# A change to a kernel

A Trainium2 kernel in raw Bass for eight cores. Each change is traced through the code before it is run; then its result is given, and at the end why.

## The inputs

The reference program's inputs, by name, type and shape, before any split over the cores:

~~~text
L0_attn_x: float32 [2, 2048, 256]
L0_attn_wq: float32 [256, 256]
L0_attn_bq: float32 [256]
L0_attn_wu: float32 [256, 256]
L0_attn_bu: float32 [256]
L0_ffn_ln_gamma: float32 [256]
L0_ffn_ln_beta: float32 [256]
L0_ffn_fc1_q: int32 [256, 1024]
L0_ffn_fc1_scales: float32 [2, 1024]
L0_ffn_fc1_bias: float32 [1024]
L0_ffn_fc2_q: int32 [1024, 256]
L0_ffn_fc2_scales: float32 [8, 256]
L0_ffn_fc2_bias: float32 [256]
~~~

## The kernel

This version passes the check below. Parts that the changes do not touch are left out, as marked.

~~~python
from contextlib import ExitStack
import numpy as np
import concourse.bass as bass
import concourse.mybir as mybir
F32 = mybir.dt.float32
F32R = mybir.dt.float32r
I32 = mybir.dt.int32
ALU = mybir.AluOpType
ACT = mybir.ActivationFunctionType
AX = mybir.AxisListType
NCORES = 8
P = 128
EMB = 256
HD = 16
CH = EMB // HD
ROWS = 512
GROUPS = ROWS // P
EH = EMB // P
PLACES = CH // EH
F = 1024
FC = F // P
# ... lines 22 to 27 left out
QT = 512
QS = P * CH // QT
VW = 32
# ... lines 31 to 38 stand in the diff
HALVES = 2 * CHUNKS
NEWTON = 3
FC1_UNITS = [("fc1", f, k) for f in range(FC) for k in range(EH)]
FC2_UNITS = [("fc2", h, f) for h in range(EH) for f in range(FC)]
UNITS = [("keys", 1), ("keys", 2), ("turn_h", 0), ("turn_h", 1), ("turn_q", 0), ("turn_q", 1), ("keys", 3)]\
    + FC1_UNITS[:3] + [("tops",)] + FC1_UNITS[3:] + [("turn_x", 0), ("turn_x", 1)] + FC2_UNITS
# ... lines 45 to 55 left out
    places, unit, projected = {}, 0, 0
    for i, (halves, before, chunks, behind) in enumerate(STEPS):
# ... lines 58 to 75 left out
WEIGHED_BEFORE = {n: chunks.start for halves, _, chunks, _ in STEPS for n in halves}
for n in range(RING, HALVES):
    assert (n - RING) // 2 < WEIGHED_BEFORE[n]
def build_program():
    nc = bass.Bass("TRN2", target_bir_lowering=False, num_devices=NCORES)
# ... lines 81 to 94 stand in the diff
            return ctx.enter_context(nc.sbuf_tensor(name, shape, dt))
        def sem(name):
            return ctx.enter_context(nc.semaphore(name))
        with ExitStack() as early:
            w1_again = early.enter_context(nc.sbuf_tensor("w1_again", [P, EH * F], I32))
            w2_again = early.enter_context(nc.sbuf_tensor("w2_again", [P, FC * EMB], I32))
            w_lo = early.enter_context(nc.sbuf_tensor("w_lo", [P, FC * EMB], F32R))
            w1_int = early.enter_context(nc.sbuf_tensor("w1_int", [P, EH * F], I32))
            w2_int = early.enter_context(nc.sbuf_tensor("w2_int", [P, FC * EMB], I32))
            key_rows = early.enter_context(nc.sbuf_tensor("key_rows", [P, CH, 2 * COPIES, 2, HD], F32R))
            query_rows = early.enter_context(nc.sbuf_tensor("query_rows", [P, CH, 2, 2, HD], F32R))
            q0_hi = early.enter_context(nc.sbuf_tensor("q0_hi", [P, CH, HD], F32R))
            q0_lo = early.enter_context(nc.sbuf_tensor("q0_lo", [P, CH, HD], F32R))
        ring = sb("ring", [P, RING, 2 * QT])
        y_hi = sb("y_hi", [P, FC, ROWS], F32R)
        y_lo = sb("y_lo", [P, FC, ROWS], F32R)
        keys = sb("keys", [P, GROUPS, CH, P], F32R)
# ... lines 112 to 118 stand in the diff
        hT = sb("hT", [P, EH, ROWS])
        hT_hi = sb("hT_hi", [P, EH, ROWS], F32R)
        hT_lo = sb("hT_lo", [P, EH, ROWS], F32R)
        wq_sb = sb("wq_sb", [P, EH, EMB])
        wu_sb = sb("wu_sb", [P, EH, EMB])
# ... lines 124 to 129 stand in the diff
        own_diag = sb("own_diag", [P, LATER, P])
        q_sq = sb("q_sq", [P, GROUPS, EMB])
        y_tanh_sb = sb("y_tanh_sb", [P, 2, ROWS])
        y_sb = sb("y_sb", [P, 2, ROWS])
        y_pre = sb("y_pre", [P, 3, ROWS])
        u = sb("u", [P, EH, ROWS])
# ... lines 136 to 138 left out
        ones = sb("ones", [P, P])
# ... lines 140 to 142 left out
        ln_mv = sb("ln_mv", [P, GROUPS, 2])
        ln_half = sb("ln_half", [P, 2 * GROUPS])
        ln_rstd = sb("ln_rstd", [P, 2 * GROUPS])
# ... lines 146 to 156 left out
        res = sb("res", [P, 2, EH, P])
        acc_T = sb("acc_T", [P, QT])
        attn = sb("attn", [P, EH, P])
# ... lines 160 to 166 stand in the diff
        half_max = q_hi[:, 0, 0, :].bitcast(F32).rearrange("p (t h) -> p t h", h=2)
        row_max = q_hi[:, 0, 1, 0:CHUNKS].bitcast(F32)
# ... lines 169 to 171 left out
        gate = hn[:, :, :].rearrange("p g e -> p (g e)").rearrange("p (h n) -> p h n", h=EH)
# ... lines 173 to 178 left out
        bq_c, bu_c, gamma_c, beta_c, b2_c = (column(EH) for _ in range(5))
# ... lines 180 to 182 left out
        scores_ps = ctx.enter_context(nc.psum_tensor("scores", [P, SCORE_SLOTS * 2 * QT], F32))
        accs_ps = ctx.enter_context(nc.psum_tensor("accs", [P, 2 * QT], F32))
# ... lines 185 to 192 stand in the diff
        bq_loaded = sem("bq_loaded")
        ident_ready = sem("ident_ready")
        ones_ready = sem("ones_ready")
        ones_r_ready = sem("ones_r_ready")
        value_ones_ready = sem("value_ones_ready")
        x0_cols_loaded = sem("x0_cols_loaded")
# ... lines 199 to 204 stand in the diff
        first_centred = sem("first_centred")
        centred = sem("centred")
        ln_step = [sem("ln_first_step"), sem("ln_rest_step")]
        xn_ready = sem("xn_ready")
        hn_ready = sem("hn_ready")
        q_rows_ready = sem("q_rows_ready")
        q0_hi_ready = sem("q0_hi_ready")
        q0_lo_ready = sem("q0_lo_ready")
        key_hi_spread = [sem("key_hi_first_spread"), sem("key_hi_rest_spread")]
        key_lo_spread = [sem("key_lo_first_spread"), sem("key_lo_rest_spread")]
        query_hi_spread = sem("query_hi_spread")
# ... lines 216 to 222 stand in the diff
        stacked = [None] + [sem(f"stacked{g}") for g in range(1, GROUPS)]
        q_sq_ready = sem("q_sq_ready")
        values_ready = sem("values_ready")
# ... lines 226 to 271 left out
        def rows_of(g):
            return slice(g * P, (g + 1) * P)
# ... lines 274 to 281 left out
        def s_place(g, h):
            return acc_ps[g % 2][:, h * P:(h + 1) * P] if g < GROUPS - 1 else bank[h][:, 0:P]
# ... lines 284 to 290 stand in the diff
        def spread_queries(part, half):
            return query_rows[:, half * CH // 2:(half + 1) * CH // 2, part, :, :]
        def row_part(part, which):
            n = which.stop - which.start
# ... lines 295 to 304 stand in the diff
            sp.dma_start(wu_sb[:, :, :], wu_t).then_inc(late_loaded, 16)
            def stack(g, part, key_place, query_place):
                flat = part[:, g - 1, :, :].bitcast(F32)
                for copy in range(COPIES):
                    for place in key_place:
                        start = copy * K_ROWS + place * HD
                        sp.dma_start(keys[start:start + HD, g, :, :].bitcast(F32)
# ... lines 312 to 317 left out
            for g in range(1, GROUPS):
                sp.wait_ge(q_hi_ready, 1 if g < LATER else 2)
                stack(g, q_hi, (0, 2), (0, 1))
                sp.wait_ge(q_lo_ready, 1 if g < LATER else 2)
                stack(g, q_lo, (1, 3), (2, 3))
            def store(again):
                for g in range(GROUPS):
                    if g < GROUPS - 1:
                        sp.wait_ge(res_ready, again * (GROUPS - 1) + g + 1)
                    else:
                        sp.wait_ge(last_res_ready, EH * (again + 1))
# ... lines 329 to 335 left out
            sp.wait_ge(wide_ready, 1)
# ... lines 337 to 339 left out
            with sp.If(is_wide):
                sp.dma_start(w1_again[:, :], fc1_q).then_inc(w_loaded[0], 16)
                sp.dma_start(w2_again[:, :], fc2_q).then_inc(w_loaded[1], 16)
                sp.wait_ge(neg_ready, 2)
# ... lines 344 to 346 left out
                for b in range(2):
                    sp.wait_ge(stored[b], 2 * 16 * GROUPS // 2)
        @block.gpsimd
        def _(pool):
            pool.memset(ones[:, :], 1.0).then_inc(ones_ready, 1)
# ... lines 352 to 356 left out
            pool.memset(values[:, :, :, HD:VW], 1.0).then_inc(value_ones_ready, 1)
            pool.wait_ge(ones_ready, 1)
            pool.tensor_scalar(ones_r[:, :], ones[0:2, :], 1.0, 0.0, ALU.mult, ALU.add).then_inc(ones_r_ready, 1)
            def square(g):
                pool.wait_ge(values_ready, g + 1)
                pool.tensor_tensor(q_sq[:, g, :].rearrange("p (c d) -> p c d", d=HD), values[:, g, :, 0:HD],
                                   values[:, g, :, 0:HD], ALU.mult).then_inc(q_sq_ready, 1)
            def round_weights(n):
                pool.wait_ge(w_loaded[n], 16)
                pool.tensor_scalar((w1_hi, w2_hi)[n][:, :], (w1_int, w2_int)[n][:, :], -128.0, 1.0,
                                   ALU.add, ALU.mult).then_inc(w_hi_ready, 1)
            pool.wait_ge(q0_hi_ready, 1)
            for half in range(2):
                pool.tensor_scalar(spread_queries(0, half), q0_hi[:, half * CH // 2:(half + 1) * CH // 2, :].bitcast(F32).unsqueeze(2)
                                   .to_broadcast([P, CH // 2, 2, HD]), 1.0, 0.0, ALU.mult, ALU.add).then_inc(query_hi_spread, 1)
            pool.wait_ge(own_diag_ready, 1)
# ... lines 373 to 384 stand in the diff
                                 q_rows[:, g, :].rearrange("p (h d c) -> p h c d", h=EH, d=HD)).then_inc(values_ready, 1)
                square(g)
            for h in range(EH):
                pool.wait_ge(side_free, side_count(0, ("turn_h", h)))
                pool.tensor_scalar(hT_hi[:, h, :], hT[:, h, :], 1.0, 0.0, ALU.mult, ALU.add).then_inc(hT_hi_ready, 1)
# ... lines 390 to 396 stand in the diff
                    n = again * FC + f
                    pool.wait_ge(y_ready, n + 1)
                    pool.tensor_scalar(y_hi[:, f, :], y[f % 2], 1.0, 0.0, ALU.mult, ALU.add).then_inc(y_hi_ready, 1)
                    pool.wait_ge(y_hi_ready, n + 1)
                    pool.tensor_tensor(y_lo[:, f, :], y[f % 2], y_hi[:, f, :].bitcast(F32), ALU.subtract)\
# ... lines 402 to 410 left out
            def finish(again):
                for g in range(GROUPS - 1):
# ... lines 413 to 415 left out
                        pool.wait_ge(stored[g % 2], 16 * (again * 2 + g // 2))
# ... lines 417 to 423 stand in the diff
            pool.wait_ge(x_cols_loaded, 16)
# ... lines 425 to 428 left out
            with pool.If(is_wide):
                feed_forward(1)
                pool.wait_ge(gate_ready, 2 * GROUPS)
# ... lines 432 to 445 stand in the diff
            act.activation(q_sq[:, 0, :].rearrange("p (c d) -> p c d", d=HD), values[:, 0, :, 0:HD], ACT.Square)\
                .then_inc(q_sq_ready, 1)
            act.wait_ge(q0_lo_ready, 1)
            for half in range(2):
                act.activation(spread_queries(1, half), q0_lo[:, half * CH // 2:(half + 1) * CH // 2, :].bitcast(F32).unsqueeze(2)
# ... lines 451 to 459 stand in the diff
                if n >= 2:
# ... lines 461 to 489 left out
        @block.vector
# ... lines 491 to 496 stand in the diff
                dve.tensor_scalar(ln_rstd[:, part].bitcast(I32), ln_half[:, part].bitcast(I32), 1, None,
                                  ALU.logical_shift_right).then_inc(step, 1)
                yield
                dve.wait_ge(step, count + 1)
                dve.tensor_scalar(ln_rstd[:, part].bitcast(I32), ln_rstd[:, part].bitcast(I32), -1.0,
                                  RSQRT_GUESS, ALU.mult, ALU.add).then_inc(step, 1)
                yield
                count += 2
                for _ in range(NEWTON):
                    dve.wait_ge(step, count)
                    if last - first == 1:
                        dve.scalar_tensor_tensor(out=ln_tmp[:, part], in0=ln_rstd[:, part], scalar=ln_half[:, part],
                                                 in1=ln_rstd[:, part], op0=ALU.mult, op1=ALU.mult).then_inc(step, 1)
                        yield
                        count += 1
                    else:
                        dve.tensor_tensor(ln_tmp[:, part], ln_rstd[:, part], ln_rstd[:, part], ALU.mult).then_inc(step, 1)
                        yield
                        dve.wait_ge(step, count + 1)
                        dve.tensor_tensor(ln_tmp[:, part], ln_tmp[:, part], ln_half[:, part], ALU.mult).then_inc(step, 1)
                        yield
                        count += 2
                    dve.wait_ge(step, count)
                    dve.scalar_tensor_tensor(out=ln_rstd[:, part], in0=ln_tmp[:, part], scalar=1.5,
                                             in1=ln_rstd[:, part], op0=ALU.add, op1=ALU.mult).then_inc(step, 1)
                    yield
# ... lines 523 to 537 stand in the diff
                dve.wait_ge(x_loaded[0], 16)
                dve.bn_stats(stats[:, 0, :], x_in[:, 0, :]).then_inc(step, 1)
                dve.wait_ge(step, 1)
                dve.bn_aggr(ln_mv[:, 0, :], stats[:, 0, :]).then_inc(step, 1)
                dve.wait_ge(step, 2)
                dve.tensor_scalar(ln_half[:, 0:1], ln_mv[:, 0, 1:2], EPS, -0.5, ALU.add, ALU.mult).then_inc(step, 1)
                for _ in inverse_deviation(step, 3, 0, 1):
# ... lines 545 to 552 stand in the diff
                    dve.wait_ge(step, g)
# ... lines 554 to 559 stand in the diff
                dve.wait_ge(raw_saved, 1)
                for g in range(1, 3):
                    centre(g, q_rows[:, g, :])
                    yield
                dve.tensor_scalar(ln_half[:, 1:GROUPS], ln_mv[:, 1:GROUPS, 1], EPS, -0.5, ALU.add, ALU.mult).then_inc(step, 1)
                yield
                dve.tensor_scalar(ln_half[:, GROUPS:2 * GROUPS], ln_mv[:, :, 1], -0.5 * (1.0 + EPS), -0.5 * EPS * EPS,
                                  ALU.mult, ALU.add).then_inc(step, 1)
                yield
                yield from inverse_deviation(step, 2 * LATER + 2, 1, 2 * GROUPS)
                dve.wait_ge(step, 2 * LATER + 2 + 2 + 3 * NEWTON)
                for g in range(1, GROUPS):
# ... lines 572 to 577 stand in the diff
                dve.tensor_reduce(length2[:, g, :], q_sq[:, g, :].rearrange("p (c d) -> p c d", d=HD), AX.X, ALU.add)\
                    .then_inc(length2_ready, 1)
            def own_tops(first, last):
                dve.wait_ge(length2_ready, last)
                dve.tensor_reduce(own_top[:, first:last], length2[:, first:last, :], AX.X, ALU.max).then_inc(own_top_ready, 1)
                dve.wait_ge(own_top_ready, min(first, 1) + 1)
# ... lines 584 to 586 left out
            def head_shifts(first, last, source):
                dve.tensor_reduce(head_top[:, first:last], source.rearrange("p (g n) -> p g n", n=P), AX.X, ALU.max)\
                    .then_inc(head_top_ready, 1)
                dve.wait_ge(head_top_ready, min(first, 1) + 1)
                dve.tensor_scalar(shift[:, first:last], head_top[:, first:last], -SCALE, None, ALU.mult)\
# ... lines 592 to 605 stand in the diff
                .then_inc(q0_lo_ready, 1)
            dve.wait_ge(q0_lo_ready, 1)
# ... lines 608 to 610 left out
            own_tops(0, 1)
            dve.wait_ge(key_bank_turned, 1)
# ... lines 613 to 622 stand in the diff
            def save_keys0(i):
                dve.wait_ge(side_in_psum, side_count(0, ("keys", i)))
# ... lines 625 to 628 left out
            def split_q(i):
                unit, first, last = ("turn_q", i), (0, 2)[i], (2, 3)[i]
                part = bank_of(0, unit)[:, 0:(last - first) * EMB].rearrange("p (g h n) -> p g h n", h=EH, n=P)
                dve.wait_ge(side_in_psum, side_count(0, unit))
                dve.tensor_copy(q_hi[:, first:last, :, :], part).then_inc(q_hi_ready, 1)
# ... lines 634 to 638 left out
            def halve_scales():
                dve.wait_ge(cols_loaded, 16)
                dve.tensor_scalar(b2_half[:, :], b2_c, 0.5, None, ALU.mult).then_inc(halves_ready, 1)
                dve.tensor_scalar(s2_quarter[:, :, :].rearrange("p h f -> p (h f)"), s2_c, 0.25, None, ALU.mult)\
                    .then_inc(halves_ready, 1)
            def turn_x(h):
# ... lines 645 to 647 left out
                dve.tensor_scalar(x_half[:, h, :], bank_of(0, unit), b2_half[:, h:h + 1], None, ALU.add).then_inc(side_free, 1)
            def turn_h(h):
                unit = ("turn_h", h)
                dve.wait_ge(side_in_psum, side_count(0, unit))
                dve.tensor_scalar(hT[:, h, :], bank_of(0, unit), gamma_c[:, h:h + 1], beta_c[:, h:h + 1],
                                  ALU.mult, ALU.add).then_inc(side_free, 1)
# ... lines 654 to 689 left out
            def normalise(again, g):
# ... lines 691 to 705 left out
                for k in range(EH):
                    mine = slice(k * blocks, (k + 1) * blocks)
                    dve.wait_ge(rden_ready, EH * n + k + 1)
                    dve.tensor_tensor(attn[:, k, :].rearrange("p (s m d) -> p s m d", m=2, d=HD),
                                      tokens[:, mine, 0:HD].rearrange("p (m s) d -> p s m d", m=2),
                                      rden[:, mine].rearrange("p (m s) -> p s m", m=2).unsqueeze(3)
                                      .to_broadcast([P, blocks // 2, 2, HD]), ALU.mult).then_inc(attn_ready, 1)
                if n:
                    dve.wait_ge(s_in_psum, EH * n)
                for k in range(EH):
                    dve.wait_ge(attn_ready, EH * n + k + 1)
                    dve.transpose(attn_T[:, k, :], attn[:, k, :]).then_inc(attn_T_ready, 1)
            def save_s(again, g):
# ... lines 719 to 726 left out
                for h in range(EH):
                    dve.wait_ge(s_in_psum, EH * n + h + 1)
                    s_part, bias = s_place(g, h), bu_c[:, h:h + 1]
                    if g < GROUPS - 1:
                        dve.tensor_scalar(s_cols[:, g, h, :], s_part, bias, None, ALU.add).then_inc(s_saved, 1)
                    else:
                        dve.scalar_tensor_tensor(out=s_cols[:, g, h, :], in0=s_part, scalar=bias, in1=gate[:, h, rows_of(g)],
                                                 op0=ALU.add, op1=ALU.mult).then_inc(s_saved, 1)
# ... lines 735 to 741 stand in the diff
                    dve.wait_ge(w_hi_ready, part + 1)
                    dve.tensor_reduce(w_top[:, part:part + 1], (w1_hi, w2_hi)[part][:, :].bitcast(F32), AX.X, ALU.max,
# ... lines 744 to 748 left out
                dve.tensor_scalar(excess[:, 0:2], w_top[:, :], 1.0 / EXACT_INTEGER, None, ALU.mult).then_inc(excess_ready, 1)
# ... lines 750 to 753 left out
            def side(unit):
# ... lines 755 to 772 left out
                if unit in FC1_UNITS[EH + 1::EH]:
                    hidden(0, which[0] - 1)
# ... lines 775 to 783 stand in the diff
                    own_tops(1, GROUPS)
                if unit == ("fc2", 1, 0):
# ... lines 786 to 811 left out
            dve.tensor_reduce(excess_all[:, :], acc_ps[0][0:1, 0:P], AX.X, ALU.max).then_inc(excess_ready, 1)
# ... lines 813 to 817 left out
            with dve.If(is_wide):
# ... lines 819 to 844 left out
                dve.tensor_scalar(neg_hi[:, :], score_ps[2][0:CHUNKS, 0:P], -1.0, None, ALU.mult).then_inc(neg_ready, 1)
                dve.tensor_scalar(neg[:, :], score_ps[2][0:CHUNKS, 0:P], -1.0, None, ALU.mult).then_inc(row_max_turned, 1)
                dve.wait_ge(row_max_turned, 2)
                dve.wait_ge(neg_ready, 1)
                dve.tensor_tensor(neg_lo[:, :], neg[:, :], neg_hi[:, :].bitcast(F32), ALU.subtract).then_inc(neg_ready, 1)
# ... lines 850 to 853 left out
        def _(pe):
            def turn_q(g, place):
                for h in range(EH):
                    mm = pe.transpose(place[:, h * P:(h + 1) * P], q_rows[:, g, h * P:(h + 1) * P], ident[:, :])
                return mm
            def keep_warm(place, times):
                for _ in range(times):
                    pe.matmul(place[:, 0:P], ones[:, :], ones[:, :], start=True, stop=True)
            def turn_queries0(i):
                for c in range(4 * i, 4 * i + 4):
                    mm = pe.transpose(query_bank[i][:, (c % 4) * P:(c % 4 + 1) * P], query_rows[:, 2 * c:2 * c + 2, :, :, :]
                                      .bitcast(F32).rearrange("p c l r d -> p (c l r d)"), ident[:, :])
                mm.then_inc(query_bank_turned, 1)
            def turn_keys0(i):
                for t in range(4 * i, 4 * i + 4):
                    mm = pe.transpose(key_bank[i][:, (t % 4) * P:(t % 4 + 1) * P], key_rows[:, t, :, :, :].bitcast(F32)
                                      .rearrange("p r l d -> p (r l d)"), ident[:, :])
                return mm
            def head_tops(first, last, place):
                mm = pe.matmul(place, ones[:, :], own_diag[:, 0:last - first, :].rearrange("p g n -> p (g n)"),
                               start=True, stop=True)
# ... lines 875 to 892 stand in the diff
            pe.wait_ge(ident_ready, 2)
# ... lines 894 to 900 left out
            head_tops(0, 1, top0_ps).then_inc(tops_in_psum, 1)
# ... lines 902 to 904 left out
            def side(again, unit):
                n = INDEX[unit]
                place = acc_ps[1 if again else (HEAD_OF_SIDE[n] + 1) % 2]
                done = side_count(again, unit)
# ... lines 909 to 914 left out
                def side_is_free():
                    if done > 1:
                        pe.wait_ge(side_free, done - 1)
# ... lines 918 to 923 left out
                if kind == "keys":
# ... lines 925 to 929 left out
                    mm = turn_keys0(which[0])
                elif kind == "turn_q":
# ... lines 932 to 934 left out
                    for i, g in enumerate(groups):
                        mm = turn_q(g, place[:, i * EMB:(i + 1) * EMB])
                elif kind in ("turn_h", "turn_x"):
# ... lines 938 to 940 left out
                    for g in range(GROUPS):
                        mm = pe.transpose(place[:, g * P:(g + 1) * P], rows[:, g, h * P:(h + 1) * P], ident[:, :])
                elif kind == "tops":
                    pe.wait_ge(own_diag_ready, GROUPS)
                    side_is_free()
                    mm = head_tops(1, GROUPS, place[:, 0:LATER * P])
                elif kind == "fc1":
# ... lines 948 to 953 left out
                    for i, (w, lo) in enumerate(zip(w1, parts)):
                        mm = pe.matmul(place, w[:, k * F + f * P:k * F + (f + 1) * P], (hT_hi, hT_lo)[lo][:, k, :],
                                       start=(i == 0), stop=(i == len(parts) - 1))
                else:
# ... lines 958 to 963 left out
                    for i, (w, lo) in enumerate(zip(w2, parts)):
                        mm = pe.matmul(place, w[:, f * EMB + h * P:f * EMB + (h + 1) * P], (y_hi, y_lo)[lo][:, f, :],
                                       start=(i == 0), stop=(i == len(parts) - 1))
                mm.then_inc(side_in_psum, 1)
            def score(target, t, h, shifted):
                g, c = divmod(t, CH)
                for b in range(COPIES):
                    half = slice(b * K_ROWS, (b + 1) * K_ROWS)
                    mm = pe.matmul(target[:, b * QT:(b + 1) * QT], keys[half, g, c, :],
                                   queries[half, g, 4 * h:4 * h + 4, :].rearrange("p c n -> p (c n)"),
                                   start=True, stop=not shifted)
                if shifted:
                    for b in range(COPIES):
                        mm = pe.matmul(target[:, b * QT:(b + 1) * QT], ones_r[:, :], shift_rows(g)[:, b, 4 * h:4 * h + 4, :],
                                       start=False, stop=True)
                return mm
            def score_half(again, n):
                t, h = divmod(n, 2)
                g, c = divmod(t, CH)
                if not again and g == 0:
# ... lines 984 to 990 stand in the diff
                    pe.wait_ge(stacked[g], 16 * STACKS)
                if n >= SCORE_SLOTS:
                    pe.wait_ge(exped, again * HALVES + n - SCORE_SLOTS + 1)
                score(score_ps[n % SCORE_SLOTS], t, h, again).then_inc(scored, 1)
            def weigh(again, t):
                g, c = divmod(t, CH)
                if c == 0:
                    if not again:
                        pe.wait_ge(values_ready, g + 1)
                        if g == 0:
                            pe.wait_ge(value_ones_ready, 1)
                            pe.wait_ge(raw_saved, 1)
# ... lines 1003 to 1007 left out
                for q in range(QS):
                    mm = pe.matmul(acc_ps[g % 2][q * VW:(q + 1) * VW, :], values[:, g, c, :],
                                   ring[:, (2 * t + q // 2) % RING, q % 2 * QT:(q % 2 + 1) * QT], start=(c == 0), stop=(c == CH - 1),
                                   skip_group_check=True)
                if c == CH - 1:
                    mm.then_inc(pv_done, 1)
            def project(again, g):
                pe.wait_ge(late_loaded, 16)
                n = group_count(again, g)
                if g < GROUPS - 1:
# ... lines 1018 to 1020 left out
                    for h in range(EH):
                        for k in range(EH):
                            mm = pe.matmul(s_place(g, h), wu_sb[:, k, h * P:(h + 1) * P], attn_T[:, k, :],
                                           start=(k == 0), stop=(k == EH - 1))
                    mm.then_inc(s_in_psum, EH)
                else:
                    for k in range(EH):
                        pe.wait_ge(attn_T_ready, EH * n + k + 1)
                        for h in range(EH):
                            mm = pe.matmul(s_place(g, h), wu_sb[:, k, h * P:(h + 1) * P], attn_T[:, k, :],
                                           start=(k == 0), stop=(k == EH - 1))
                            if k == EH - 1:
                                mm.then_inc(s_in_psum, 1)
# ... lines 1034 to 1039 left out
                        side(again, what)
            def attention(again):
# ... lines 1042 to 1047 stand in the diff
                    side_at(again, i, True)
                if not again:
                    pe.wait_ge(side_free, SIDE)
# ... lines 1051 to 1057 stand in the diff
            is_wide = pe.value_load(wide[0:1, 0:1])
            with pe.If(is_wide):
                pe.wait_ge(s_saved, EH * GROUPS)
                pe.wait_ge(w_lo_ready, 1)
                for unit in FC1_UNITS:
# ... lines 1063 to 1066 left out
                for t in range(CHUNKS):
                    for h in range(2):
                        if t:
                            pe.wait_ge(rowmax_reduced, 2 * t + h - 1)
                        score(score_ps[h], t, h, False).then_inc(rowmax_scored, 1)
                pe.wait_ge(row_max_ready, 1)
                pe.transpose(score_ps[2][0:CHUNKS, 0:P], row_max[:, :], ident[:, :]).then_inc(row_max_turned, 1)
# ... lines 1074 to 1078 left out
def kernel(L0_attn_x, L0_attn_wq, L0_attn_bq, L0_attn_wu, L0_attn_bu, L0_ffn_ln_gamma, L0_ffn_ln_beta,
# ... lines 1080 to 1083 left out
    def by_place(a):
        a = np.asarray(a)
        return a.reshape(a.shape[:-1] + (EH, PLACES, HD)).swapaxes(-1, -2).reshape(a.shape)
    shape = L0_attn_x.shape
    x = np.asarray(L0_attn_x).reshape(NCORES, ROWS, EMB)
    wq_t = by_place(np.asarray(L0_attn_wq).T).reshape(EH, P, EMB).transpose(1, 0, 2)
    wu_t = np.asarray(L0_attn_wu).T.reshape(EH, 2, EH, 2, HD, EMB).transpose(1, 0, 3, 4, 2, 5).reshape(P, EH, EMB)
    fc1_q = np.asarray(L0_ffn_fc1_q).reshape(EH, P, F).transpose(1, 0, 2).reshape(P, EH * F)
    fc2_q = np.asarray(L0_ffn_fc2_q).reshape(FC, P, EMB).transpose(1, 0, 2).reshape(P, FC * EMB)
    s1 = np.asarray(L0_ffn_fc1_scales).reshape(EH, FC, P).transpose(2, 1, 0).reshape(P, FC * EH)
    s2 = np.asarray(L0_ffn_fc2_scales).reshape(FC, EH, P).transpose(2, 1, 0).reshape(P, EH * FC)
# ... lines 1095 to 1106 stand in the diff
    return np.ascontiguousarray(np.concatenate(rows, axis=0).reshape(shape))
~~~

## The check

Each version is built for the chip and then run in the instruction-level simulator with its race detector on. The run must end, and the outputs must be finite and agree with the reference within bounds. A version can fail by a data race, a semaphore race, a deadlock, NaN or inf, wrong values, a read of memory that it has not written, or a refusal by the build. The simulator fills memory that was never written with NaN and refuses most reads of bytes that still belong to an earlier tile.

## Change 1, to the kernel above

~~~diff
--- before.py
+++ after.py
@@ -31,8 +31,8 @@
 K_ROWS = 4 * HD
 COPIES = P // K_ROWS
 LATER = GROUPS - 1
-WARM = (9, 18)
-REST_STEPS = (2, 7)
+WARM = (8, 7, 18)
+REST_STEPS = (22, 7)
 RING = 6
 SCORE_SLOTS = 3
 CHUNKS = GROUPS * CH
@@ -81,14 +81,14 @@
     def dram(name, shape, dt=F32, kind="ExternalInput"):
         return nc.dram_tensor(name, shape, dt, kind=kind).ap()
     n_columns = 5 * EH + FC + FC * EH + EH * FC
-    x_rows = dram("x_rows", [GROUPS, P, EMB])
-    x_cols = dram("x_cols", [EH, P, ROWS])
+    x_rows = dram("x_rows", [P, GROUPS, EMB])
+    x_cols = dram("x_cols", [P, GROUPS, EH * P])
     wq_t = dram("wq_t", [P, EH, EMB])
     wu_t = dram("wu_t", [P, EH, EMB])
     fc1_q = dram("fc1_q", [P, EH * F], I32)
     fc2_q = dram("fc2_q", [P, FC * EMB], I32)
     columns = dram("columns", [P, n_columns])
-    bq_rows = dram("bq_rows", [P, EMB])
+    bq_row = dram("bq_row", [1, EMB])
     out_cols = dram("out_cols", [EH, P, ROWS], kind="ExternalOutput")
     with ExitStack() as ctx:
         def sb(name, shape, dt=F32):
@@ -112,7 +112,7 @@
         queries = sb("queries", [P, GROUPS, PLACES, P], F32R)
         values = sb("values", [P, GROUPS, CH, VW])
         x_in = sb("x_in", [P, GROUPS, EMB])
-        xT = sb("xT", [P, EH, ROWS])
+        xT = sb("xT", [P, GROUPS, EH, P])
         xn = sb("xn", [P, GROUPS, EMB])
         hn = sb("hn", [P, GROUPS, EMB])
         x_half = sb("x_half", [P, EH, ROWS])
@@ -124,6 +124,7 @@
         w1_hi = sb("w1_hi", [P, EH * F], F32R)
         w2_hi = sb("w2_hi", [P, FC * EMB], F32R)
         cols = sb("cols", [P, n_columns])
+        bq_sb = sb("bq_sb", [1, EMB])
         q_hi = sb("q_hi", [P, LATER, EH, P], F32R)
         q_lo = sb("q_lo", [P, LATER, EH, P], F32R)
         q_rows = sb("q_rows", [P, GROUPS, EMB])
@@ -160,7 +161,8 @@
         attn_T = sb("attn_T", [P, EH, P])
         minus_ones = attn[:, 0, :]
         minus_w_sum = acc_T[:, 0:EMB]
-        bq_bc = attn_T[:, :, :].rearrange("p h n -> p (h n)")
+        minus_w_sum_by_place = attn_T[:, :, :].rearrange("p h n -> p (h n)")
+        bq_bc = acc_T[:, EMB:2 * EMB]
         y_tanh = [y_tanh_sb[:, b, :] for b in range(2)]
         y = [y_sb[:, b, :] for b in range(2)]
         s_cols = hT[:, :, :].rearrange("p h n -> p (h n)").rearrange("p (g h n) -> p g h n", h=EH, n=P)
@@ -185,8 +187,8 @@
         score_ps = [scores_ps[:, i * 2 * QT:(i + 1) * 2 * QT] for i in range(SCORE_SLOTS)]
         acc_ps = [accs_ps[:, 0:QT], accs_ps[:, QT:2 * QT]]
         bank = [scores_ps[:, i * QT:(i + 1) * QT] for i in range(2 * SCORE_SLOTS)]
-        x_loaded = [sem(f"x_loaded{g}") for g in range(GROUPS)]
-        wq_loaded = [sem(f"wq_loaded{k}") for k in range(EH)]
+        x_loaded = [sem("x_first_loaded"), sem("x_rest_loaded")]
+        wq_loaded = sem("wq_loaded")
         cols_loaded = sem("cols_loaded")
         w_loaded = [sem("w1_loaded"), sem("w2_loaded")]
         late_loaded = sem("late_loaded")
@@ -199,6 +201,8 @@
         x_cols_loaded = sem("x_cols_loaded")
         minus_ones_ready = sem("minus_ones_ready")
         w_sum_in_psum = sem("w_sum_in_psum")
+        bq_in_psum = sem("bq_in_psum")
+        w_sum_by_place = sem("w_sum_by_place")
         w_sum_saved = sem("w_sum_saved")
         raw_in_psum = sem("raw_in_psum")
         raw_saved = sem("raw_saved")
@@ -216,7 +220,7 @@
         query_lo_spread = sem("query_lo_spread")
         query_bank_turned = sem("query_bank_turned")
         key_bank_turned = sem("key_bank_turned")
-        queries0_ready = [sem("queries0_first_ready"), sem("queries0_rest_ready")]
+        queries0_ready = sem("queries0_ready")
         keys0_ready = sem("keys0_ready")
         q_hi_ready = sem("q_hi_ready")
         q_lo_ready = sem("q_lo_ready")
@@ -284,7 +288,7 @@
         query_bank = [bank[4], bank[5]]
         key_bank = [bank[2], acc_ps[1], acc_ps[1], acc_ps[1]]
         raw_ps = [bank[0][:, 0:EMB], acc_ps[0][:, 0:EMB], acc_ps[0][:, EMB:2 * EMB], acc_ps[1][:, 0:EMB]]
-        w_sum_ps, top0_ps = bank[1][:, 0:EMB], bank[3][:, 0:P]
+        w_sum_ps, bq_ps, top0_ps = bank[1][:, 0:EMB], bank[1][:, EMB:2 * EMB], bank[3][:, 0:P]
         FIRST_KEYS, REST_KEYS = slice(0, 4), slice(4, CH)
         def spread_keys(part, which):
             return key_rows[:, which, :, part, :]
@@ -295,10 +299,10 @@
             return (q0_hi, q0_lo)[part][:, which, :].bitcast(F32).unsqueeze(2).to_broadcast([P, n, 2 * COPIES, HD])
         @block.sync
         def _(sp):
-            sp.dma_start(x_in[:, 0, :], x_rows[0]).then_inc(x_loaded[0], 16)
-            sp.dma_start(wq_sb[:, 0, :], wq_t[:, 0, :]).then_inc(wq_loaded[0], 16)
-            for g in range(1, GROUPS):
-                sp.dma_start(x_in[:, g, :], x_rows[g]).then_inc(x_loaded[g], 16)
+            sp.dma_start(x_in[:, 0, :], x_rows[:, 0, :]).then_inc(x_loaded[0], 16)
+            sp.dma_start(wq_sb[:, :, :], wq_t).then_inc(wq_loaded, 16)
+            sp.dma_start(x_in[:, 1:GROUPS, :], x_rows[:, 1:GROUPS, :]).then_inc(x_loaded[1], 16)
+            sp.wait_ge(x_loaded[1], 16)
             sp.dma_start(cols[:, :], columns).then_inc(cols_loaded, 16)
             sp.dma_start(w1_int[:, :], fc1_q).then_inc(w_loaded[0], 16)
             sp.dma_start(w2_int[:, :], fc2_q).then_inc(w_loaded[1], 16)
@@ -373,12 +377,6 @@
             pool.tensor_scalar(spread_keys(0, REST_KEYS), row_part(0, REST_KEYS), 1.0, 0.0, ALU.mult, ALU.add)\
                 .then_inc(key_hi_spread[1], 1)
             round_weights(0)
-            def normalise_rows(dst, first, done):
-                for g in range(GROUPS):
-                    pool.tensor_scalar(dst[:, g, :], x_in[:, g, :], ln_mv[:, g, 0:1], ln_rstd[:, first + g:first + g + 1],
-                                       ALU.subtract, ALU.mult).then_inc(done, 1)
-            pool.wait_ge(ln_step[1], 2 * LATER + 2 + 2 + 3 * NEWTON)
-            normalise_rows(hn, GROUPS, hn_ready)
             for g in range(1, GROUPS):
                 pool.wait_ge(q_rows_ready, g)
                 pool.tensor_copy(values[:, g, :, 0:HD].rearrange("p (c h) d -> p h c d", h=EH),
@@ -390,7 +388,6 @@
                 pool.wait_ge(hT_hi_ready, h + 1)
                 pool.tensor_tensor(hT_lo[:, h, :], hT[:, h, :], hT_hi[:, h, :].bitcast(F32), ALU.subtract)\
                     .then_inc(hT_lo_ready, 1)
-            normalise_rows(xn, 0, xn_ready)
             round_weights(1)
             def feed_forward(again):
                 for f in range(FC):
@@ -417,7 +414,7 @@
                     pool.tensor_tensor(res[:, g % 2, :, :], s_cols[:, g, :, :], gate[:, :, rows_of(g)], ALU.mult)\
                         .then_inc(gated, 1)
                     pool.wait_ge(gated, again * (GROUPS - 1) + g + 1)
-                    pool.tensor_tensor(res[:, g % 2, :, :], res[:, g % 2, :, :], xT[:, :, rows_of(g)], ALU.add)\
+                    pool.tensor_tensor(res[:, g % 2, :, :], res[:, g % 2, :, :], xT[:, g, :, :], ALU.add)\
                         .then_inc(res_ready, 1)
             feed_forward(0)
             pool.wait_ge(gate_ready, GROUPS)
@@ -432,14 +429,16 @@
                 finish(1)
         @block.scalar
         def _(act):
-            act.dma_start(xT[:, :, rows_of(0)], x_cols[:, :, rows_of(0)].rearrange("h p n -> p h n")).then_inc(x0_cols_loaded, 16)
-            act.dma_start(wq_sb[:, 1, :], wq_t[:, 1, :]).then_inc(wq_loaded[1], 16)
-            act.dma_start(xT[:, :, P:ROWS], x_cols[:, :, P:ROWS].rearrange("h p n -> p h n")).then_inc(x_cols_loaded, 16)
-            act.dma_start(bq_bc, bq_rows).then_inc(bq_loaded, 16)
+            act.dma_start(xT[:, 0, :, :].rearrange("p h n -> p (h n)"), x_cols[:, 0, :]).then_inc(x0_cols_loaded, 16)
+            act.dma_start(bq_sb[:, :], bq_row).then_inc(bq_loaded, 16)
+            act.dma_start(xT[:, 1:GROUPS, :, :].rearrange("p g h n -> p g (h n)"), x_cols[:, 1:GROUPS, :]).then_inc(x_cols_loaded, 16)
             act.wait_ge(ones_ready, 1)
             act.activation(warm_exp[:, :], ones[:, 0:1], ACT.Exp)
             act.wait_ge(w_sum_in_psum, 1)
-            act.activation(minus_w_sum, w_sum_ps, ACT.Copy).then_inc(w_sum_saved, 1)
+            act.activation(minus_w_sum_by_place.rearrange("p (c h d) -> p c h d", h=EH, d=HD),
+                           w_sum_ps.rearrange("p (h d c) -> p c h d", h=EH, d=HD), ACT.Copy).then_inc(w_sum_by_place, 1)
+            act.wait_ge(bq_in_psum, 1)
+            act.activation(acc_T[:, :], bank[1], ACT.Copy).then_inc(w_sum_saved, 1)
             act.wait_ge(q0_hi_ready, 1)
             act.activation(spread_keys(0, FIRST_KEYS), row_part(0, FIRST_KEYS), ACT.Copy).then_inc(key_hi_spread[0], 1)
             act.wait_ge(values_ready, 1)
@@ -451,9 +450,10 @@
                                .to_broadcast([P, CH // 2, 2, HD]), ACT.Copy).then_inc(query_lo_spread, 1)
             act.wait_ge(raw_in_psum, 3)
             act.activation(q_rows[:, 1:3, :].rearrange("p g e -> p (g e)"), acc_ps[0], ACT.Copy).then_inc(raw_saved, 1)
-            act.wait_ge(query_bank_turned, 1)
-            act.activation(queries[:, 0, 0:4, :].rearrange("p c n -> p (c n)"), query_bank[0], ACT.Copy)\
-                .then_inc(queries0_ready[0], 1)
+            for i in range(2):
+                act.wait_ge(query_bank_turned, i + 1)
+                act.activation(queries[:, 0, i * 4:(i + 1) * 4, :].rearrange("p c n -> p (c n)"), query_bank[i], ACT.Copy)\
+                    .then_inc(queries0_ready, 1)
             def tanh(again, f):
                 n = again * FC + f
                 act.wait_ge(side_free, side_count(again, ("fc1", f, EH - 1)))
@@ -491,6 +491,7 @@
         def _(dve):
             by_place = "p (h d c) -> p c h d"
             rows_by_place = "p (c h) d -> p c h d"
+            flat_by_place = "p (c h d) -> p c h d"
             def inverse_deviation(step, count, first, last):
                 part = slice(first, last)
                 dve.wait_ge(step, count)
@@ -523,15 +524,18 @@
                     count += 1
             def centre_first():
                 dve.wait_ge(raw_in_psum, 1)
-                dve.wait_ge(w_sum_saved, 1)
-                dve.scalar_tensor_tensor(out=raw_ps[0], in0=minus_w_sum, scalar=ln_mv[:, 0, 0:1], in1=raw_ps[0],
+                dve.wait_ge(w_sum_by_place, 1)
+                dve.scalar_tensor_tensor(out=q_rows[:, 0, :].rearrange(flat_by_place, h=EH, d=HD),
+                                         in0=minus_w_sum_by_place.rearrange(flat_by_place, h=EH, d=HD), scalar=ln_mv[:, 0, 0:1],
+                                         in1=raw_ps[0].rearrange(by_place, h=EH, d=HD),
                                          op0=ALU.mult, op1=ALU.add).then_inc(first_centred, 1)
             def centre(g, raw):
                 dve.scalar_tensor_tensor(out=q_rows[:, g, :], in0=minus_w_sum, scalar=ln_mv[:, g, 0:1], in1=raw,
                                          op0=ALU.mult, op1=ALU.add).then_inc(centred, 1)
-            def scaled(out, layout):
-                return dve.scalar_tensor_tensor(out=out, in0=raw_ps[0].rearrange(layout, h=EH, d=HD),
-                                                scalar=ln_rstd[:, 0:1], in1=bq_bc.rearrange(layout, h=EH, d=HD),
+            def scaled(out):
+                return dve.scalar_tensor_tensor(out=out.rearrange(rows_by_place, h=EH),
+                                                in0=q_rows[:, 0, :].rearrange(flat_by_place, h=EH, d=HD),
+                                                scalar=ln_rstd[:, 0:1], in1=bq_ps.rearrange(by_place, h=EH, d=HD),
                                                 op0=ALU.mult, op1=ALU.add)
             def first_norm():
                 step = ln_step[0]
@@ -545,8 +549,8 @@
                     pass
             def rest_norm():
                 step = ln_step[1]
+                dve.wait_ge(x_loaded[1], 16)
                 for g in range(1, GROUPS):
-                    dve.wait_ge(x_loaded[g], 16)
                     dve.bn_stats(stats[:, g, :], x_in[:, g, :]).then_inc(step, 1)
                     yield
                 for g in range(1, GROUPS):
@@ -554,6 +558,7 @@
                     dve.bn_aggr(ln_mv[:, g, :], stats[:, g, :]).then_inc(step, 1)
                     yield
                 dve.wait_ge(step, 2 * LATER)
+                dve.wait_ge(w_sum_saved, 1)
                 dve.wait_ge(raw_in_psum, GROUPS)
                 centre(3, raw_ps[3])
                 yield
@@ -572,6 +577,13 @@
                     dve.wait_ge(centred, LATER)
                     dve.scalar_tensor_tensor(out=q_rows[:, g, :], in0=q_rows[:, g, :], scalar=ln_rstd[:, g:g + 1], in1=bq_bc,
                                              op0=ALU.mult, op1=ALU.add).then_inc(q_rows_ready, 1)
+                    yield
+                yield from normalise_rows(hn, GROUPS, hn_ready)
+                yield from normalise_rows(xn, 0, xn_ready)
+            def normalise_rows(dst, first, done):
+                for g in range(GROUPS):
+                    dve.tensor_scalar(dst[:, g, :], x_in[:, g, :], ln_mv[:, g, 0:1], ln_rstd[:, first + g:first + g + 1],
+                                      ALU.subtract, ALU.mult).then_inc(done, 1)
                     yield
             def lengths(g):
                 dve.wait_ge(q_sq_ready, g + 1)
@@ -592,14 +604,12 @@
                     .then_inc(shift_ready, 1)
             first_norm()
             rest = rest_norm()
-            for _ in range(REST_STEPS[0]):
-                next(rest)
             centre_first()
             dve.wait_ge(first_centred, 1)
             dve.wait_ge(ln_step[0], 3 + 2 + 2 * NEWTON)
-            dve.wait_ge(bq_loaded, 16)
-            scaled(q0_hi[:, :, :].rearrange(rows_by_place, h=EH), by_place).then_inc(q0_hi_ready, 1)
-            scaled(values[:, 0, :, 0:HD].rearrange(rows_by_place, h=EH), by_place).then_inc(values_ready, 1)
+            dve.wait_ge(bq_in_psum, 1)
+            scaled(q0_hi[:, :, :]).then_inc(q0_hi_ready, 1)
+            scaled(values[:, 0, :, 0:HD]).then_inc(values_ready, 1)
             dve.wait_ge(q0_hi_ready, 1)
             dve.wait_ge(values_ready, 1)
             dve.tensor_tensor(q0_lo[:, :, :], values[:, 0, :, 0:HD], q0_hi[:, :, :].bitcast(F32), ALU.subtract)\
@@ -613,10 +623,8 @@
             dve.tensor_copy(keys[:, 0, FIRST_KEYS, :].rearrange("p c n -> p (c n)"), key_bank[0]).then_inc(keys0_ready, 1)
             dve.wait_ge(tops_in_psum, 1)
             head_shifts(0, 1, top0_ps)
-            dve.wait_ge(query_bank_turned, 2)
-            dve.tensor_copy(queries[:, 0, 4:8, :].rearrange("p c n -> p (c n)"), query_bank[1]).then_inc(queries0_ready[1], 1)
             dve.tensor_copy(spread_keys(1, REST_KEYS), row_part(1, REST_KEYS)).then_inc(key_lo_spread[1], 1)
-            for _ in range(REST_STEPS[1]):
+            for _ in range(REST_STEPS[0]):
                 next(rest)
             def bank_of(again, unit):
                 return acc_ps[1 if again else (HEAD_OF_SIDE[INDEX[unit]] + 1) % 2]
@@ -735,7 +743,7 @@
                 if g == GROUPS - 1:
                     for h in range(EH):
                         dve.wait_ge(s_saved, EH * n + h + 1)
-                        dve.tensor_tensor(res[:, g % 2, h, :], s_cols[:, g, h, :], xT[:, h, rows_of(g)], ALU.add)\
+                        dve.tensor_tensor(res[:, g % 2, h, :], s_cols[:, g, h, :], xT[:, g, h, :], ALU.add)\
                             .then_inc(last_res_ready, 1)
             def excesses(part):
                 if part < 2:
@@ -775,9 +783,11 @@
                 if unit == ("fc2", 0, 1):
                     hidden(0, FC - 1)
                 if unit == ("keys", 1):
-                    for _ in rest:
-                        pass
+                    for _ in range(REST_STEPS[1]):
+                        next(rest)
                     halve_scales()
+                if unit in FC1_UNITS:
+                    next(rest, None)
                 if unit == ("turn_q", 1):
                     for q in range(1, GROUPS):
                         lengths(q)
@@ -875,18 +885,20 @@
                 return mm
             def raw(g):
                 for k in range(EH):
-                    if g == 0:
-                        pe.wait_ge(wq_loaded[k], 16)
-                    mm = pe.matmul(raw_ps[g], xT[:, k, rows_of(g)], wq_sb[:, k, :], start=(k == 0), stop=(k == EH - 1))
+                    mm = pe.matmul(raw_ps[g], xT[:, g, k, :], wq_sb[:, k, :], start=(k == 0), stop=(k == EH - 1))
                 mm.then_inc(raw_in_psum, 1)
             pe.wait_ge(ones_ready, 1)
             keep_warm(bank[4], WARM[0])
             pe.wait_ge(minus_ones_ready, 1)
-            pe.wait_ge(x0_cols_loaded, 16)
-            raw(0)
+            pe.wait_ge(wq_loaded, 16)
             for k in range(EH):
                 mm = pe.matmul(w_sum_ps, minus_ones, wq_sb[:, k, :], start=(k == 0), stop=(k == EH - 1))
             mm.then_inc(w_sum_in_psum, 1)
+            pe.wait_ge(x0_cols_loaded, 16)
+            raw(0)
+            pe.wait_ge(bq_loaded, 16)
+            pe.wait_ge(w_sum_by_place, 1)
+            pe.matmul(bq_ps, ones[0:1, :], bq_sb[:, :], start=True, stop=True).then_inc(bq_in_psum, 1)
             pe.wait_ge(x_cols_loaded, 16)
             for g in range(1, GROUPS):
                 raw(g)
@@ -984,7 +996,7 @@
                     if c % 4 == 0 and h == 0:
                         pe.wait_ge(keys0_ready, c // 4 + 1)
                     if t == 0:
-                        pe.wait_ge(queries0_ready[h], 1)
+                        pe.wait_ge(queries0_ready, h + 1)
                     if n == 1:
                         pe.wait_ge(head_top_ready, 1)
                 elif not again and c == 0 and h == 0:
@@ -1042,6 +1054,9 @@
                 for i, (halves, _, chunks, _) in enumerate(STEPS):
                     for n in halves:
                         score_half(again, n)
+                        if n == SCORE_SLOTS - 1 and not again:
+                            pe.wait_ge(raw_saved, 1)
+                            keep_warm(acc_ps[0], WARM[1])
                     side_at(again, i, False)
                     for t in chunks:
                         weigh(again, t)
@@ -1051,7 +1066,7 @@
                     pe.wait_ge(s_saved, EH * (GROUPS - 1))
                     pe.wait_ge(excess_ready, 6)
                     pe.transpose(acc_ps[0][0:1, 0:P], excess_top[:, :], ident[:, :]).then_inc(check_in_psum, 1)
-                keep_warm(score_ps[2], WARM[1])
+                keep_warm(score_ps[2], WARM[2])
                 project(again, GROUPS - 1)
             attention(0)
             pe.wait_ge(wide_ready, 1)
@@ -1095,12 +1110,13 @@
     columns = np.concatenate([halves(by_place(L0_attn_bq)), halves(L0_attn_bu), halves(L0_ffn_ln_gamma),
                               halves(L0_ffn_ln_beta), halves(L0_ffn_fc2_bias), halves(L0_ffn_fc1_bias), s1, s2], axis=1)
     shared = {"wq_t": wq_t, "wu_t": wu_t, "fc1_q": fc1_q, "fc2_q": fc2_q, "columns": columns,
-              "bq_rows": np.broadcast_to(by_place(L0_attn_bq), (P, EMB))}
+              "bq_row": by_place(L0_attn_bq).reshape(1, EMB)}
     shared = {name: np.ascontiguousarray(a) for name, a in shared.items()}
     in_maps = []
     for core in range(NCORES):
-        in_maps.append({"x_rows": np.ascontiguousarray(x[core].reshape(GROUPS, P, EMB)),
-                        "x_cols": np.ascontiguousarray(x[core].T.reshape(EH, P, ROWS)), **shared})
+        in_maps.append({"x_rows": np.ascontiguousarray(x[core].reshape(GROUPS, P, EMB).swapaxes(0, 1)),
+                        "x_cols": np.ascontiguousarray(x[core].T.reshape(EH, P, GROUPS, P).transpose(1, 2, 0, 3)
+                                                     .reshape(P, GROUPS, EH * P)), **shared})
     nc = build_program()
     done = run_bass_kernel_spmd(nc, in_maps, core_ids=list(range(NCORES)))
     rows = [done.results[core]["out_cols"].reshape(EMB, ROWS).T for core in range(NCORES)]
~~~

### Trace

1. The diff, hunk by hunk.
- Constants: `WARM` gains an entry; `REST_STEPS` becomes (22, 7).
- DRAM: `x_rows` [P,4,256], `x_cols` [P,4,256], `bq_row` [1,256].
- SBUF: `xT` becomes [P,4,2,128]; `bq_sb` [1,256] is new (1 KiB). `minus_w_sum_by_place` lies in `attn_T`; `bq_bc` moves to `acc_T[:, 256:512]`.
- Semaphores: `x_loaded` has two entries; `wq_loaded` and `queries0_ready` become single; `bq_in_psum` and `w_sum_by_place` are new.
- PSUM: `bq_ps` is the second half of `bank[1]`.
- SP and ACT loads are merged.
- Pool: `normalise_rows` and its `ln_step[1]` wait go; the `xT` index changes.
- ACT: two copies out of `bank[1]`; both query banks.
- DVE: `centre_first` and `scaled` use new layouts; `rest_norm` gains the hn and xn rows; its steps are redistributed.
- PE: w_sum precedes `raw(0)`; a bias matmul is added; a warm block writes `acc_ps[0]`; query waits change.
- Host: arrays are reshaped to match.

2. Host layouts. `x[core].T` has row h·128+p and column g·128+n. `reshape(EH, P, GROUPS, P).transpose(1, 2, 0, 3)` gives [p,g,h,n], which is `xT`. `raw(g)` takes `xT[:, g, k, :]` as [128,128] against `wq_sb[:, k, :]`, as before. Pool's `xT[:, g, :, :]` and DVE's `xT[:, g, h, :]` select the old elements. `x_rows` swaps its first two axes to match `x_in`. All consistent.

3. Loads. `wq_loaded` gets 16 from one DMA and PE waits 16. `x_loaded[1]` gets 16 from one DMA; SP and DVE both wait 16. Nothing else increments them in the printed lines. `bq_loaded` reaches 16 before the PE matmul reads `bq_sb`.

4. Bias matmul. `pe.matmul(bq_ps, ones[0:1, :], bq_sb[:, :], ...)` has K=1, M=128, N=256, both operands fp32 at partition 0, output 1 KiB within one bank. Each output row equals the bias. `ones_ready` was waited earlier.
Does `start=True` destroy w_sum in the first half of `bank[1]`? The Trainium skill's PSUM page says the first matmul clears written bits over the whole bank, not data. No w_sum matmul follows, so the data stands for ACT's whole-bank copy. ACT's first read ends before the matmul because PE waits `w_sum_by_place` 1.

5. Layouts of group 0. ACT writes `attn_T` in (c h d) order from w_sum in (h d c) order; c=8, h=2, d=16. `centre_first` writes `q_rows[:, 0, :]` in (c h d), reading `raw_ps[0]` through (h d c). `scaled` reads that flat form and `bq_ps` through (h d c), writing (c h) d. The element sets agree. Each DVE instruction has one PSUM tensor input: `raw_ps[0]`, then `bq_ps`. Pool's copies and the printed `turn_q` use of `q_rows` concern later groups, so the changed order of row 0 has no printed reader besides `scaled`. `first_centred` 1 orders the write before the read.

6. Order on `bank[1]`. After `bq_in_psum` 1, ACT runs `act.activation(acc_T[:, :], bank[1], ACT.Copy)`, and DVE, waiting on the same value, runs `scaled` twice on `bq_ps`. Are the two ordered? No: DVE waits for `w_sum_saved` only in `rest_norm`, which follows. These are two reads of the same bank from different engines. For silicon, the PSUM page counts reads against reads as a collision, so this is a real hazard on the chip. Both only read, so no order between them changes a byte in a memory model without that port rule. Whether the simulator's detector counts two reads as a bank conflict is not shown by the code. This remains open.

7. Reuse of `bank[0]` and `bank[1]`. Score half 0 writes them. PE first waits `queries0_ready` 1, which ACT increments after its `bank[1]` copy in its FIFO queue, and `keys0_ready` 1. DVE reaches that keys copy only after waiting `q0_hi_ready` and `values_ready`, so both bias reads have ended.
Half 1 waits `queries0_ready` 2, so both `bank[4]` and `bank[5]` have been copied before half 2 writes `score_ps[2]`. Half 1 also waits `head_top_ready`.

8. `rest_norm`, counted in yields: 3 stats, 3 aggr (6), centre 3 (7), centre 1 and 2 (9), two half scalings (11), two guesses (13), three Newton rounds of three (22). Then q_rows 3 (25), hn 4 (29), xn 4 (33). The 22 steps end exactly after Newton. The step semaphore is 6+2+2+9=19, equal to `2 * LATER + 2 + 2 + 3 * NEWTON`. The seven at ("keys", 1) cover q_rows and hn. The first four fc1 units take xn; later units meet `next(rest, None)`. With 16 fc1 units before `turn_x`, `xn_ready` reaches 4. `hn_ready` reaches 4 at ("keys", 1), before both `turn_h` units.

9. Does that order deadlock? The 22 steps wait `x_loaded[1]`, `w_sum_saved`, `raw_in_psum` 4 and `raw_saved` 1. PE issues the raw products before the attention sides. ACT needs `q0_hi_ready`, `values_ready` and `q0_lo_ready`, all incremented by DVE before the 22 steps. ACT then saves raw at `raw_in_psum` 3. PE's bias matmul needs only `bq_loaded` and `w_sum_by_place`. No cycle. Pool loses its `ln_step[1]` wait together with the code that needed it and still waits `q_rows_ready` g.

10. `acc_T` and `attn_T`. `centre` and the q_rows step read `acc_T` after `w_sum_saved`. The last such read comes at yield 25 in ("keys", 1). The later writer of `acc_T` stands in left-out lines, in DVE's `normalise` if anywhere printed by name; its order cannot be read. `attn_T` is written again by DVE transposes, after `centre_first`.

11. Warm block. `if n == SCORE_SLOTS - 1 and not again` waits `raw_saved` 1, then writes `acc_ps[0][:, 0:P]`. ACT's read of raw 1 and 2 has ended. The `STEPS` table is left out; a weighing of chunk 0 before half 2 would be overwritten. The first weighing starts with `start=(c == 0)`, so a warm block in front of it leaves no trace. `keys` and other group 0 sides use `acc_ps[1]`.
`raw_ps[3]` is in `acc_ps[1]`: DVE's centre 3 already came after `key_lo_spread[1]` before the change, at step 7 of 2+7, so that spread was not what protected it; PE's waits there are left out and unaltered.

12. Weighing. Counts, layouts, producers and waits all close. The riskiest new access is the pair of reads on `bank[1]` in step 6. It changes no data where reads do not conflict, and the write before it is closed by `pe.wait_ge(w_sum_by_place, 1)` and the reuse after it by step 7. If the check counts two readers of a bank as a conflict, the failure would be a PSUM bank conflict there. No write is unordered in the printed lines, so the forecast leans to a pass with that reservation.

Verdict before the run: it passes the check (chance of passing: 66 in 100).

### Result

The version failed with a data race.

~~~text
PsumBankConflict: PSUM bank conflict (core 0): DVE READ(scores) and the earlier Activation READ(scores) both use PSUM bank 1, partitions 0-31, and nothing orders them: the earlier instruction is Activation instruction #6 and engine DVE is only synchronized with Activation instructions through #5.
Prior Instruction I-318 : ACT Activation out=[dt.float32@acc_T_set:[[512, 128], [1, 512]]] in=[dt.float32@scores_set+512:[[3072, 128], [1, 512]], 0, 1, 0] func=ActivationFunctionType.Copy  update:S[w_sum_saved]++1
Current Instruction I-938 : DVE TensorScalarPtr out=[dt.float32r@q0_hi_set:[[256, 128], [1, 256]]] in=[dt.float32@q_rows_set:[[1024, 128], [1, 256]], dt.float32@ln_rstd_set:[[8, 128], [1, 1]], dt.float32@scores_set+768:[[3072, 128], [1, 8], [8, 32]]] op0=AluOpType.mult reverse0=False op1=AluOpType.add reverse1=False apply_transpose=False is_tensor_scalar_addr=False is_scalar_tensor_tensor=True is_tensor_tensor_scan=False negate_second_output=False  update:S[q0_hi_ready]++1
~~~

## Trying a fix

Step 6 found this fault. Activation I-318 is the copy of `bank[1]` that increments `w_sum_saved`. DVE I-938, incrementing `q0_hi_ready`, is the first `scaled`, reading `bq_ps` at scores+768. A repair can put both `scaled` reads behind `w_sum_saved`, which ACT raises without needing anything from DVE's `scaled`.

~~~diff
--- before.py
+++ after.py
@@ -609,4 +609,5 @@
             dve.wait_ge(ln_step[0], 3 + 2 + 2 * NEWTON)
             dve.wait_ge(bq_in_psum, 1)
+            dve.wait_ge(w_sum_saved, 1)
             scaled(q0_hi[:, :, :]).then_inc(q0_hi_ready, 1)
             scaled(values[:, 0, :, 0:HD]).then_inc(values_ready, 1)
~~~

Both `scaled` reads now start after ACT's copy has completed, and ACT's next access to PSUM lies beyond its wait for `q0_hi_ready`. The count of `w_sum_saved` is one, and its copy needs only `bq_in_psum`, so no cycle arises. No space is added. What remains is a second fault hidden by the first, likeliest around the warm block on `acc_ps[0]` or the later reuse of `acc_T`, whose neighbours are left out. Chance of passing: 80 in 100.

The patched version passed the check.

The run confirms that the added wait orders both `scaled` reads after ACT's whole-bank copy; the patched version was not run on a chip. This cures the fault and gives up only the overlap of that copy with the two reads. The forecast's second fault did not appear. Another place to mend is `scaled` itself: behind the same wait it could read the bias from `bq_bc` in SBUF.

## Why change 1 failed

The deciding rule is by bank and quadrant, not by byte or by write. The PSUM page of the Trainium skill counts reads against reads as collisions, and the detector holds the same rule.

Before the change, ACT alone read `bank[1]` at this point: DVE took the bias from SBUF and the raw product from `bank[0]`.

A chip would be exposed too: the page reports `PSUM_COLLISION`, status 1004 and wrong read data when such accesses overlap. Whether these would overlap there was not measured.

The trace in hindsight. Step 6 found the pair and stated the skill's rule, then set it aside for "a memory model without that port rule" and left open whether the detector counts two reads. Step 12 leaned to a pass because "No write is unordered in the printed lines", although the rule does not need a write. Its "Counts, layouts, producers and waits all close" was false, since step 6 had just found two accesses to one bank with no wait between them.

Step 11 rightly excludes `key_lo_spread[1]` as the guard of `raw_ps[3]` and leaves PE's waits unread, so from the printed lines the order there is unproven, not wrong. Step 8's yield counts (22, 25, 29, 33) hold, and so does step 7's claim that both bias reads end before `bank[0]` and `bank[1]` are reused. The patched version keeps those lines and passed.

To carry over. When a change puts a new PSUM operand in a bank and quadrant that another engine also reads or writes, check that the two accesses are ordered, since on trn2 two engines collide per bank and quadrant even when both only read, whether the bytes are the same or different.
